# A change to a kernel

A Trainium2 kernel in raw Bass. Each change is traced through the code before it is run; then its result is given, and at the end why.

## The inputs

From the reference program:

~~~python
kernel_name = 'mk_xattn_ffn_d2_seqx_r8_c4bdf8'
~~~

The reference program's inputs, by name, type and shape:

~~~text
x: float32 [16, 64, 512]
ctx_4096: float32 [16, 64, 512]
mask_BxSxS2_ff0: float32 [16, 64, 64]
L0_xattn_wq: float32 [512, 4096]
L0_xattn_wk: float32 [512, 1024]
L0_xattn_wv: float32 [512, 1024]
L0_xattn_wo: float32 [4096, 512]
L0_ffn_w_gate: float32 [1376, 512]
L0_ffn_w_up: float32 [1376, 512]
L0_ffn_w_down: float32 [512, 1376]
L1_xattn_Wq: float32 [512, 4096]
L1_xattn_Wk: float32 [512, 1024]
L1_xattn_Wv: float32 [512, 1024]
L1_xattn_Wo: float32 [4096, 512]
L1_xattn_q_norm_w: float32 [128]
L1_xattn_k_norm_w: float32 [128]
L1_ffn_gamma: float32 [512]
L1_ffn_beta: float32 [512]
L1_ffn_w1: float32 [512, 512]
L1_ffn_b1: float32 [512]
L1_ffn_w3: float32 [512, 512]
L1_ffn_b3: float32 [512]
~~~

## The kernel

This version passes the check below. Parts that the changes do not touch are left out, as marked.

~~~python
from contextlib import ExitStack
import concourse.bass as bass
from concourse import mybir
F32 = mybir.dt.float32
F32R = mybir.dt.float32r
BF16 = mybir.dt.bfloat16
I32 = mybir.dt.int32
ACT = mybir.ActivationFunctionType
ALU = mybir.AluOpType
AX = mybir.AxisListType
P = 128
NB, S, DM = 16, 64, 512
TOK = NB * S
NT = TOK // P
KT = DM // P
HD = 128
NQ, NKV = 32, 8
GROUP = NQ // NKV
BANK = 512
HALF = TOK // BANK
NBH = NB // HALF
INTER = 1376
SM_SCALE = float(HD) ** -0.5
LN_EPS = 1e-5
RMS_EPS = 1e-6
ROUND = 1.5 * 2.0 ** 23
QMAX = 127.0
class Count:
    def __init__(self, sem, per=0, credit=0):
        self.sem, self.per, self.credit = sem, per, credit
    def start(self, eng):
        eng.sem_inc(self.sem, self.credit)
    def need(self, eng, it, n):
        assert n + self.credit > 0
        eng.wait_ge(self.sem, it * self.per + (self.credit + n))
class Chain:
    def __init__(self, eng, sem, per=0):
        self.eng, self.sem, self.per, self.n = eng, sem, per, 0
    def step(self, ins, it=0):
        self.n += 1
        ins.then_inc(self.sem, 1)
        self.eng.wait_ge(self.sem, it * self.per + self.n)
class State:
    pass
def split_product(eng, out, terms, first=True, last=True):
    n = 0
    for lhs_hi, lhs_lo, rhs_hi, rhs_lo in terms:
        for a, b in ((lhs_hi, rhs_hi), (lhs_lo, rhs_hi), (lhs_hi, rhs_lo)):
            ins = eng.matmul(out, a, b, start=(first and n == 0), stop=(last and n == 3 * len(terms) - 1))
            n += 1
    return ins
def raw(ap):
    return ap.bitcast(F32)
def columns(tile, together):
    if tile.shape[2] == TOK:
        return tile[:].rearrange("p k (w b s) -> p k w b s", b=NB, w=1)
    if together:
        return tile[:].rearrange("p k (b w s) -> p k w b s", b=NB, w=2)
    return tile[:].rearrange("p k (w b s) -> p k w b s", b=NB, w=2)
RAW_SLOTS = 4
C_K, C_V, C_Q, C_O = 0, 1, 2, 2 + GROUP
CHUNKS = 2 + 2 * GROUP
def need(eng, sem, n):
    if n > 0:
        eng.wait_ge(sem, n)
class AttentionWeights:
    def __init__(self, nc, st, scope, tag, wq, wk, wv, wo):
        self.raw = scope.enter_context(nc.sbuf_tensor(f"{tag}_w_raw", [P, RAW_SLOTS, BANK], F32))
        self.hi, self.lo = (scope.enter_context(nc.sbuf_tensor(f"{tag}_w_{n}", [P, CHUNKS, BANK], F32R))
# ... lines 70 to 82 left out
    def ready(self, g, chunk):
        return self.turn_of[g, chunk] + 1
    def load(self, eng, n):
        g, chunk = self.turns[n]
        slot = n % RAW_SLOTS
        dst = self.raw[:, slot]
        if chunk >= C_O:
            src = self.wo[:, g * GROUP + (chunk - C_O)]
        else:
            dst = dst.rearrange("p (k n) -> p k n", k=KT)
            src = self.qkv[C_Q][:, g * GROUP + (chunk - C_Q)] if chunk >= C_Q else self.qkv[chunk][:, g]
        need(eng, self.split, n - RAW_SLOTS + 1)
        eng.dma_start(dst, src).then_inc(self.landed[slot], 16)
    def round_chunk(self, eng, n):
        eng.wait_ge(self.landed[n % RAW_SLOTS], 16 * (n // RAW_SLOTS + 1))
        eng.activation(self.hi[:, self.turns[n][1]], self.raw[:, n % RAW_SLOTS], ACT.Copy).then_inc(self.rounded, 1)
    def split_chunk(self, eng, n):
        chunk = self.turns[n][1]
        eng.wait_ge(self.rounded, n + 1)
        eng.tensor_tensor(self.lo[:, chunk], self.raw[:, n % RAW_SLOTS], raw(self.hi[:, chunk]), ALU.subtract)\
           .then_inc(self.split, 1)
    def load_first(self, eng):
        for n in range(RAW_SLOTS):
            self.load(eng, n)
    def round_first(self, eng):
        for n in range(RAW_SLOTS):
            self.round_chunk(eng, n)
    def split_first(self, eng):
        for n in range(RAW_SLOTS):
            self.split_chunk(eng, n)
def load_inputs(nc, st, x, q_norm, k_norm, rope_cos, rope_sin, rope_cos_rows, rope_sin_rows):
    with ExitStack() as ctx:
        norm_w = ctx.enter_context(nc.sbuf_tensor("norm_w", [P, 2], F32))
        x_landed = [st.sem(f"x_landed{t}") for t in range(NT)]
        small_landed = st.sem("small_landed")
        consts, ident_zero = st.sem("consts"), st.sem("ident_zero")
# ... lines 119 to 121 left out
        def _(eng):
            for t in range(NT):
                eng.dma_start(st.x[:, t], x_rows[:, t]).then_inc(x_landed[t], 16)
        @block.gpsimd
        def _(eng):
            eng.memset(st.ident[:], 0.0).then_inc(ident_zero, 1)
            eng.memset(st.ones[:], 1.0).then_inc(consts, 1)
            eng.wait_ge(ident_zero, 1)
            eng.affine_select(out=st.ident[:], in_=st.ident[:], compare_op=ALU.not_equal, fill=1.0,
                              base=0, pattern=[[-1, P]], channel_multiplier=1).then_inc(consts, 1)
        @block.scalar
        def _(eng):
            eng.dma_start(norm_w[:, 0:1], q_norm.rearrange("(p a) -> p a", a=1)).then_inc(small_landed, 16)
            eng.dma_start(norm_w[:, 1:2], k_norm.rearrange("(p a) -> p a", a=1)).then_inc(small_landed, 16)
            eng.dma_start(st.rope_cos[:], rope_cos).then_inc(small_landed, 16)
            eng.dma_start(st.rope_sin[:], rope_sin).then_inc(small_landed, 16)
            eng.dma_start(st.rope_cos_rows[:], rope_cos_rows).then_inc(small_landed, 16)
            eng.dma_start(st.rope_sin_rows[:], rope_sin_rows).then_inc(small_landed, 16)
        @block.vector
        def _(eng):
            for t in range(NT):
                eng.wait_ge(x_landed[t], 16)
                eng.bn_stats(st.stats[:, t], st.x[:, t]).then_inc(st.stats_done, 1)
            eng.wait_ge(small_landed, 96)
            eng.scalar_tensor_tensor(st.qk_norm[:], norm_w[:, 0:1], SM_SCALE, norm_w[:, 1:2], ALU.mult, ALU.mult)\
               .then_inc(consts, 1)
RSQRT_SEED = float(0x5F3759DF)
RSQRT_STEPS = 10
def rsqrt(chain, eng, v, y, t, it=0):
    chain.step(eng.tensor_scalar(y.bitcast(I32), v.bitcast(I32), -0.5, RSQRT_SEED, ALU.mult, ALU.add), it)
    for n in range(3):
        chain.step(eng.tensor_tensor(t, y, y, ALU.mult), it)
        chain.step(eng.scalar_tensor_tensor(t, t, -0.5, v, ALU.mult, ALU.mult), it)
        last = eng.scalar_tensor_tensor(y, t, 1.5, y, ALU.add, ALU.mult)
        if n < 2:
            chain.step(last, it)
    return last
def norm_columns(nc, st, tag, weights, together=False, ctx_t=None):
    with ExitStack() as ctx:
        def sb(name, shape, dt=F32):
            return ctx.enter_context(nc.sbuf_tensor(f"{tag}_{name}", shape, dt))
        agg = sb("agg", [P, NT, 2])
        var, rstd, tmp = (sb(n, [P, NT]) for n in ("var", "rstd", "tmp"))
        xn = sb("xn", [P, 2, DM])
        cols = [ctx.enter_context(nc.psum_tensor(f"{tag}_cols{i}", [P, BANK], F32)) for i in range(4)]
# ... lines 167 to 175 left out
        def dest(tile, t):
            return columns(tile, together)[:, :, x_source, 2 * t:2 * t + 2, :]
        def ctx_dest(tile, k):
            return columns(tile, together)[:, k, 0]
        def ctx_src(k):
            return stage[:, k].rearrange("p (b s) -> p b s", b=NB)
        def src(t):
            return cols[t % 4][:].rearrange("p (k b s) -> p k b s", k=KT, b=2)
        def lower_ctx(eng, k):
            eng.wait_ge(ctx_rounded, k + 1)
            eng.tensor_tensor(ctx_dest(st.kv_lo, k), ctx_src(k), raw(ctx_dest(st.kv_hi, k)), ALU.subtract)\
               .then_inc(ctx_split, 1)
        @block.sync
        def _(eng):
            if ctx_t is not None:
                for k in range(KT):
                    eng.dma_start(stage[:, k], ctx_cols[:, k]).then_inc(ctx_landed[k], 16)
            weights.load_first(eng)
        @block.gpsimd
        def _(eng):
            if ctx_t is not None:
                for k in range(KT // 2):
                    lower_ctx(eng, k)
            weights.split_first(eng)
        @block.vector
        def _(eng):
            chain = Chain(eng, chained)
            def lower(t):
                eng.wait_ge(rounded, t + 1)
                eng.tensor_tensor(dest(st.kv_lo, t), src(t), raw(dest(st.kv_hi, t)), ALU.subtract).then_inc(drained, 1)
            for t in range(NT):
                ins = eng.bn_aggr(agg[:, t], st.stats[:, t])
            chain.step(ins)
            chain.step(eng.tensor_scalar(var[:], agg[:, :, 1], LN_EPS, None, ALU.add))
            chain.step(rsqrt(chain, eng, var[:], rstd[:], tmp[:]))
            def normalise(t):
                if t >= 2:
                    eng.wait_ge(turned, t - 1)
                eng.tensor_scalar(xn[:, t % 2], st.x[:, t], agg[:, t, 0:1], rstd[:, t:t + 1],
                                  ALU.subtract, ALU.mult).then_inc(xn_done, 1)
            normalise(0)
            normalise(1)
            for t in range(NT):
                if t + 2 < NT:
                    normalise(t + 2)
                lower(t)
                if ctx_t is not None and t >= NT - KT // 2:
                    lower_ctx(eng, KT // 2 + t - (NT - KT // 2))
        @block.scalar
        def _(eng):
            def round_columns(t):
                eng.wait_ge(turned, t + 1)
                eng.activation(dest(st.kv_hi, t), src(t), ACT.Copy).then_inc(rounded, 1)
            def round_ctx(k):
                eng.wait_ge(ctx_landed[k], 16)
                eng.activation(ctx_dest(st.kv_hi, k), ctx_src(k), ACT.Copy).then_inc(ctx_rounded, 1)
            for t in range(NT):
                round_columns(t)
                if ctx_t is not None and t < KT:
                    round_ctx(t)
                if t == NT // 2:
                    weights.round_first(eng)
        @block.tensor
        def _(eng):
            for t in range(NT):
                eng.wait_ge(xn_done, t + 1)
                if t >= 4:
                    eng.wait_ge(drained, t - 3)
                for k in range(KT):
                    last = eng.transpose(cols[t % 4][:, k * P:(k + 1) * P], xn[:, t % 2, k * P:(k + 1) * P],
                                         st.ident[:])
                last.then_inc(turned, 1)
class QuantFfn:
    ITEMS = [(l, t) for l in range(2) for t in range(NT)]
    FLIPS = [("w", 0, k) for k in range(KT)] + [("x", n) for n in range(7)] + [("w", 1, k) for k in range(KT)] + [
        ("x", n) for n in range(7, 16)]
    RING = 4
    LATE = (13, 15)
    def __init__(self, nc, st, scope, tag, gamma, beta, w1, b1, w3, b3, out):
        def sb(name, shape, dt=F32):
            return scope.enter_context(nc.sbuf_tensor(f"{tag}_{name}", shape, dt))
        def sem(name):
            return st.sem(f"{tag}_{name}")
# ... lines 259 to 263 left out
        def on_keys(name, shape, dt=F32):
            return scope.enter_context(nc.sbuf_tensor(f"{tag}_{name}", shape, dt, side="right"))
        self.y = on_keys("y", [P, NT, DM])
        self.w_raw = on_keys("w_raw", [P, 2, KT, DM])
        self.w_t, self.x_t = on_keys("w_t", [P, 2, KT, DM], BF16), on_keys("x_t", [P, self.RING, KT, P], BF16)
        self.diag, self.w_row = on_keys("diag", [P, 2, KT, P]), on_keys("w_row", [P, 2, DM])
        self.rows = {name: on_keys(name, [P, DM]) for name in self.row_sources}
        self.w_top, self.w_scale, self.w_inv = (sb(n, [P, 2, KT]) for n in ("w_top", "w_scale", "w_inv"))
        self.agg = sb("agg", [P, NT, 2])
        self.var, self.rstd, self.tmp, self.shift = (sb(n, [P, NT]) for n in ("var", "rstd", "tmp", "shift"))
        self.top, self.scale, self.inv = (sb(n, [P, len(self.ITEMS)]) for n in ("top", "scale", "inv"))
        self.rows_landed, self.out_landed = sem("rows_landed"), sem("out_landed")
        self.w_landed = [sem(f"w_landed{l}") for l in range(2)]
# ... lines 277 to 282 left out
        self.summed = [sem("summed"), sem("summed_late")]
    def share(self, banks, job_of, room, proj_full, proj_drained):
        self.proj, self.turned = banks
        self.job_of, self.room, self.proj_full, self.proj_drained = job_of, room, proj_full, proj_drained
    def load(self, eng):
        eng.dma_start(self.w_raw[:, 0], self.weights[0]).then_inc(self.w_landed[0], 16)
        for name, row in self.rows.items():
            eng.dma_start(row[:], self.row_sources[name].partition_broadcast(P)).then_inc(self.rows_landed, 16)
        eng.dma_start(self.w_raw[:, 1], self.weights[1]).then_inc(self.w_landed[1], 16)
    def store(self, eng):
        stored = [0, 0]
        for n in range(NT, 2 * NT):
            t, late = self.ITEMS[n][1], int(n in self.LATE)
            stored[late] += 1
            eng.wait_ge(self.summed[late], stored[late])
            eng.dma_start(self.out_rows[:, t], self.st.x[:, t]).then_inc(self.out_landed, 16)
        eng.wait_ge(self.out_landed, 16 * NT)
    def scale_weights(self, eng, chain, l):
        eng.wait_ge(self.w_landed[l], 16)
        chain.step(eng.tensor_reduce(self.w_top[:, l], self.w_raw[:, l], AX.X, ALU.max, apply_absolute_value=True))
        chain.step(eng.tensor_scalar(self.w_scale[:, l], self.w_top[:, l], 1.0 / QMAX, 1e-8, ALU.mult, ALU.max))
        eng.reciprocal(self.w_inv[:, l], self.w_scale[:, l]).then_inc(self.w_inverted, 1)
    def spread_scales(self, eng, l):
        eng.wait_ge(self.w_inverted, l + 1)
        for o in range(KT):
            ins = eng.activation(self.diag[:, l, o], self.st.ident[:], ACT.Copy, scale=self.w_scale[:, l, o:o + 1])
        ins.then_inc(self.diag_done, 1)
    def round_weights(self, eng, l):
        eng.wait_ge(self.w_inverted, l + 1)
        for o in range(KT):
            eng.tensor_scalar(self.w_raw[:, l, o], self.w_raw[:, l, o], self.w_inv[:, l, o:o + 1], ROUND, ALU.mult, ALU.add)\
               .then_inc(self.w_lined, 1)
    def turn_weights(self, eng, l):
        eng.wait_ge(self.w_lined, KT * (l + 1))
        for k in range(KT):
            flip = self.flip_of["w", l, k]
            need(eng, self.copied, flip - 1)
            for o in range(KT):
                last = eng.transpose(self.turned[flip % 2][:, o * P:(o + 1) * P], self.w_raw[:, l, o, k * P:(k + 1) * P],
                                     self.st.ident[:])
            last.then_inc(self.flipped, 1)
    def spread_weight_row(self, eng, l):
        job = self.job_of["row", l]
        eng.wait_ge(self.diag_done, l + 1)
        self.room(eng, job)
        for o in range(KT):
            last = eng.matmul(self.proj[job % 4][:, o * P:(o + 1) * P], self.st.ones[:], self.diag[:, l, o],
                              start=True, stop=True)
        last.then_inc(self.proj_full, 1)
    def copy_weights(self, eng, l):
        for k in range(KT):
            flip = self.flip_of["w", l, k]
            eng.wait_ge(self.flipped, flip + 1)
            eng.activation(self.w_t[:, l, k], self.turned[flip % 2][:], ACT.Copy, bias=-ROUND).then_inc(self.copied, 1)
    def copy_weight_row(self, eng, l):
        job = self.job_of["row", l]
        eng.wait_ge(self.proj_full, job + 1)
        eng.tensor_copy(self.w_row[:, l], self.proj[job % 4][:]).then_inc(self.proj_drained, 1)
    def take_stats(self, eng, t):
        eng.bn_stats(self.st.stats[:, t], self.st.x[:, t]).then_inc(self.stats_taken, 1)
    def scale_rows(self, eng, chain, h):
        some = slice(4 * h, 4 * h + 4)
        eng.wait_ge(self.stats_taken, 4 * h + 4)
        for t in range(4 * h, 4 * h + 4):
            ins = eng.bn_aggr(self.agg[:, t], self.st.stats[:, t])
        chain.step(ins)
        chain.step(eng.tensor_scalar(self.var[:, some], self.agg[:, some, 1], 1.0 + LN_EPS, LN_EPS * LN_EPS,
                                     ALU.mult, ALU.add))
        chain.step(rsqrt(chain, eng, self.var[:, some], self.rstd[:, some], self.tmp[:, some]))
        eng.scalar_tensor_tensor(self.shift[:, some], self.agg[:, some, 0], -1.0, self.rstd[:, some], ALU.mult, ALU.mult)\
           .then_inc(self.scaled, 1)
    def normalise(self, eng, t):
        eng.wait_ge(self.scaled, t // 4 + 1)
        eng.activation(self.y[:, t], self.st.x[:, t], ACT.Identity, bias=self.shift[:, t:t + 1],
                       scale=self.rstd[:, t:t + 1]).then_inc(self.normed, 1)
    def weigh(self, eng, t):
        if t == 0:
            eng.wait_ge(self.rows_landed, 64)
        eng.wait_ge(self.normed, t + 1)
        eng.tensor_tensor(self.y[:, t], self.y[:, t], self.rows["gamma"][:], ALU.mult).then_inc(self.weighted, 1)
    def base(self, eng, t):
        eng.wait_ge(self.normed, t + 1)
        eng.tensor_tensor(self.st.x[:, t], self.st.x[:, t], self.rows["b3"][:], ALU.add).then_inc(self.based, 1)
    def find_scale(self, eng, chain, n):
# ... lines 367 to 375 left out
        chain.step(eng.tensor_reduce(self.top[:, one], self.y[:, t], AX.X, ALU.max, apply_absolute_value=True))
        chain.step(eng.tensor_scalar(self.scale[:, one], self.top[:, one], 1.0 / QMAX, 1e-8, ALU.mult, ALU.max))
        eng.reciprocal(self.inv[:, one], self.scale[:, one]).then_inc(self.inverted, 1)
    def round(self, eng, n):
        l, t = self.ITEMS[n]
        eng.wait_ge(self.inverted, n + 1)
        eng.activation(self.y[:, t], self.y[:, t], ACT.Copy, scale=self.inv[:, n:n + 1], bias=ROUND).then_inc(self.lined, 1)
    def turn(self, eng, n):
        l, t = self.ITEMS[n]
        flip = self.flip_of["x", n]
        eng.wait_ge(self.lined, n + 1)
        need(eng, self.copied, flip - 1)
        for k in range(KT):
            last = eng.transpose(self.turned[flip % 2][:, k * P:(k + 1) * P], self.y[:, t, k * P:(k + 1) * P],
                                 self.st.ident[:])
        last.then_inc(self.flipped, 1)
    def copy(self, eng, n):
        flip = self.flip_of["x", n]
        eng.wait_ge(self.flipped, flip + 1)
        if n >= self.RING:
            eng.wait_ge(self.proj_full, self.job_of["x", n - self.RING] + 1)
        eng.activation(self.x_t[:, n % self.RING].rearrange("p k n -> p (k n)"), self.turned[flip % 2][:], ACT.Copy, bias=-ROUND)\
           .then_inc(self.copied, 1)
    def multiply(self, eng, n):
        l, t = self.ITEMS[n]
        job = self.job_of["x", n]
        eng.wait_ge(self.copied, max(self.flip_of["x", n], self.flip_of["w", l, KT - 1]) + 1)
        self.room(eng, job)
        for k in range(KT):
            last = eng.matmul(self.proj[job % 4][:], self.x_t[:, n % self.RING, k], self.w_t[:, l, k],
                              start=(k == 0), stop=(k == KT - 1))
        last.then_inc(self.proj_full, 1)
    def dequant(self, eng, n):
        l, t = self.ITEMS[n]
        job = self.job_of["x", n]
        eng.wait_ge(self.proj_full, job + 1)
        eng.wait_ge(self.proj_drained, self.job_of["row", l] + 1)
        eng.scalar_tensor_tensor(self.y[:, t], self.proj[job % 4][:], self.scale[:, n:n + 1], self.w_row[:, l],
                                 ALU.mult, ALU.mult).then_inc(self.proj_drained, 1)
    def bias(self, eng, n):
        l, t = self.ITEMS[n]
        eng.wait_ge(self.proj_drained, self.job_of["x", n] + 1)
        eng.tensor_tensor(self.y[:, t], self.y[:, t], self.rows["b1"][:], ALU.add).then_inc(self.biased, 1)
    def gelu(self, eng, n):
        l, t = self.ITEMS[n]
        eng.wait_ge(self.biased, t + 1)
        eng.activation(self.y[:, t], self.y[:, t], ACT.Gelu).then_inc(self.gelued, 1)
    def finish(self, eng, n):
        l, t = self.ITEMS[n]
        eng.wait_ge(self.proj_drained, self.job_of["x", n] + 1)
        eng.wait_ge(self.based, t + 1)
        eng.tensor_tensor(self.st.x[:, t], self.st.x[:, t], self.y[:, t], ALU.add)\
           .then_inc(self.summed[int(n in self.LATE)], 1)
def attention(nc, st, tag, rope, weights, mask=None, tail=None):
    KL = S if rope else 2 * S
    KVH = NBH * KL // (2 * P)
    TKH = NBH * KL // BANK
    SJ = TJ = TKH
    UNITS = 4 * NKV
    w_hi, w_lo, w_split = weights.hi, weights.lo, weights.split
    def filling(g, n):
        def keys(g, h):
            return [("kv", g, h, j) for j in range(KVH)]
        def outs(g, h):
            return [("out", g, h, t) for t in range(4)]
# ... lines 441 to 450 left out
    def number(*what):
        proj_job[what] = len(proj_job)
        if what[0] in ("kv", "q"):
            turn_job[what] = len(turn_job)
    def number_att(*what):
        att_job[what] = len(att_job)
        if what[0] != "out":
            turned_by[what] = len(turned_by)
# ... lines 459 to 486 left out
    def keys_after(u):
        g, n = divmod(u, 4)
        return (g, 1) if n == 1 else (g + 1, 0) if n == 3 and g + 1 < NKV else None
    with ExitStack() as ctx:
        def sb(name, shape, dt=F32):
            return ctx.enter_context(nc.sbuf_tensor(f"{tag}_{name}", shape, dt))
        def sem(name):
            return st.sem(f"{tag}_{name}")
# ... lines 495 to 510 left out
        proj = [ctx.enter_context(nc.psum_tensor(f"{tag}_proj{i}", [P, BANK], F32)) for i in range(4)]
        sco = [ctx.enter_context(nc.psum_tensor(f"{tag}_sco{i}", [P, BANK], F32)) for i in range(2)]
        att = [ctx.enter_context(nc.psum_tensor(f"{tag}_att{i}", [P, BANK], F32)) for i in range(2)]
# ... lines 514 to 526 left out
        def x_cols(tile, k, h):
            return columns(tile, not rope)[:, k, 1, NBH * h:NBH * (h + 1), :]
        def heads(ap):
            return ap.rearrange("p (k n) -> p k n", k=KT)
        def o_slice(tile, u, i):
            p, sel = u % 2, (slice(i, NBH, 2) if rope else slice(4 * i, 4 * i + 4))
            return tile[:, 2 * p:2 * p + 2, sel, :].rearrange("p g b s -> p b g s")
        def key_unit(g, h):
            return 4 * g + 2 * h
        def key_bank(g, h, i):
            return sco[(SJ * key_unit(g, h) + i) % 2]
        def att_bank(*what):
            return att[att_job[what] % 2]
        def att_room(*what):
            before = att_job[what] - 2
            kind = att_kind[before] if before >= 0 else None
            turned = turned_by[kind] + 1 if kind in turned_by else 0
            return turned, (2 * kind[1] + kind[2] + 1 if kind and kind[0] == "out" else 0)
        def room(eng, job):
            need(eng, proj_drained, job - 3)
        if tail:
            tail.share((proj, sco), proj_job, room, proj_full, proj_drained)
        def tile_of(h, j):
            return KVH * 2 * h + 2 * j
        @block.sync
        def _(eng):
            if rope:
                for g in range(2):
                    eng.dma_start(mask_sb[64 * g:64 * g + 64], mask.rearrange("b q k -> q b k")).then_inc(mask_landed, 16)
            for n in range(RAW_SLOTS, len(weights.turns)):
                weights.load(eng, n)
            if rope:
                eng.wait_ge(mask_landed, 32)
            if tail:
                eng.wait_ge(proj_full, proj_job["q", UNITS - 1, 1] + 1)
                tail.load(eng)
                tail.store(eng)
# ... lines 564 to 569 left out
                def both(tile, k):
                    return tile[:, C_K:C_V + 1, k * HD:(k + 1) * HD]
# ... lines 572 to 577 left out
            def q_job(u, a):
                g, h, chunk = u // 4, u % 4 // 2, C_Q + 2 * (u % 2) + a
                job = proj_job["q", u, a]
                eng.wait_ge(w_split, weights.ready(g, chunk))
                room(eng, job)
                split_product(eng, proj[job % 4][:], [
                    (heads(w_hi[:, chunk])[:, k], heads(w_lo[:, chunk])[:, k], x_cols(st.kv_hi, k, h), x_cols(st.kv_lo, k, h))
                    for k in range(KT)]).then_inc(proj_full, 1)
# ... lines 586 to 597 left out
            def turn_keys(g, h):
                need(eng, sco_drained, SJ * key_unit(g, h))
                for i in range(TKH):
                    if rope:
                        eng.wait_ge(rotated, turn_job["kv", g, h, KVH - 1] + 1)
                    else:
                        eng.wait_ge(k_scaled, TKH * (2 * g + h) + i + 1)
                    bank = key_bank(g, h, i)
                    for c in range(4):
                        last = eng.transpose(bank[:, c * P:(c + 1) * P], k_rows[:, 4 * i + c], st.ident[:])
                    last.then_inc(keys_full, 1)
# ... lines 609 to 667 left out
            def project(g, h, t, p):
                job = proj_job["out", g, h, t]
                eng.wait_ge(w_split, weights.ready(g, C_O + 2 * p + 1))
                eng.wait_ge(out_drained, 2 * (4 * g + 2 * h + p + 1))
                if p == 0:
                    room(eng, job)
                last = split_product(eng, proj[job % 4][:], [
                    (o_hi[:, a, 2 * t:2 * t + 2, :], o_lo[:, a, 2 * t:2 * t + 2, :], w_hi[:, C_O + a], w_lo[:, C_O + a])
                    for a in (2 * p, 2 * p + 1)], first=(p == 0), last=(p == 1))
                if p == 1:
                    last.then_inc(proj_full, 1)
            def fill_first(work):
                if work[0][0] == "kv":
                    kv_job(*work[0][1:])
                    return
                project(*work[0][1:], 0)
                project(*work[1][1:], 0)
                project(*work[0][1:], 1)
            def fill_rest(work):
                for i, what in enumerate(work[1:]):
                    if what[0] == "kv":
                        kv_job(*what[1:])
                        continue
                    if i:
                        project(*what[1:], 0)
                    project(*what[1:], 1)
# ... lines 694 to 807 left out
            def take_q(u, a):
                if rope:
                    return rope_q(u, a)
                job = proj_job["q", u, a]
                eng.wait_ge(q_squared, 2 * u + a + 1)
                eng.tensor_copy(q_cols[:, u % 4, :, a, :], proj[job % 4][:].rearrange("p (b s) -> p b s", s=S))\
                   .then_inc(proj_drained, 1)
            def q_means(u):
                if rope:
                    return
                job = proj_job["sum", u]
                eng.wait_ge(proj_full, job + 1)
                eng.tensor_scalar(q_mean[:, u % 2], proj[job % 4][:, 0:NBH], 1.0 / HD, RMS_EPS, ALU.mult, ALU.add)\
                   .then_inc(proj_drained, 1)
            def q_refine(u):
                if rope:
                    return
                eng.wait_ge(proj_drained, proj_job["sum", u] + 1)
                chain.step(rsqrt(chain, eng, q_mean[:, u % 2], q_rms[:, u % 2], q_tmp[:, u % 2]))
# ... lines 827 to 859 left out
            def out_low(u):
                for i in range(2):
                    eng.wait_ge(out_rounded, 2 * u + i + 1)
                    bank = att_bank("out", u, i)[:].rearrange("p (b g s) -> p b g s", g=2, s=S)
                    eng.tensor_tensor(o_slice(o_lo, u, i), bank, raw(o_slice(o_hi, u, i)), ALU.subtract)\
                       .then_inc(out_drained, 1)
            def add_out(g, h, t):
                job, row = proj_job["out", g, h, t], 4 * h + t
                eng.wait_ge(proj_full, job + 1)
                eng.tensor_tensor(st.x[:, row], proj[job % 4][:], st.x[:, row], ALU.add).then_inc(proj_drained, 1)
                if g == NKV - 1:
                    eng.wait_ge(proj_drained, job + 1)
                    if tail:
                        tail.take_stats(eng, row)
                    else:
                        eng.bn_stats(st.stats[:, row], st.x[:, row]).then_inc(st.stats_done, 1)
            def take(what):
                if what[0] == "out":
                    add_out(*what[1:])
                elif rope:
                    rope_k(*what[1:])
                else:
                    take_k(*what[1:])
# ... lines 883 to 955 left out
        def _(eng):
            def round_w(g, *chunks):
                if g == NKV:
                    return
                for chunk in chunks:
                    weights.round_chunk(eng, weights.turn_of[g, chunk])
            def copy_v(g, h, j):
                job, half, pair = proj_job["kv", g, h, j], 2 * g + h, tile_of(h, j)
                bank = proj[job % 4][:].rearrange("p (b w d) -> p b w d", b=2, w=2)
                eng.wait_ge(proj_full, job + 1)
                if not rope:
                    if j % 2 == 0:
                        need(eng, k_summed, 2 * half + j // 2 - 1)
                    eng.activation(k_squares[:, j // 2, 2 * (j % 2):2 * (j % 2) + 2], bank[:, :, 0], ACT.Square)
                eng.activation(v_rows[:, pair:pair + 2], bank[:, :, 1], ACT.Copy).then_inc(v_copied, 1)
            def square_q(u, a):
                if rope:
                    return
                job = proj_job["q", u, a]
                eng.wait_ge(proj_full, job + 1)
                eng.activation(squares[:, u % 2, :, a, :], proj[job % 4][:].rearrange("p (b s) -> p b s", s=S), ACT.Square)\
                   .then_inc(q_squared, 1)
            def copy_keys(g, h):
                for i in range(TKH):
                    eng.wait_ge(keys_full, TKH * (2 * g + h) + i + 1)
                    part = slice((TKH * h + i) * BANK, (TKH * h + i + 1) * BANK)
                    eng.activation(k_cols[:, part], key_bank(g, h, i)[:], ACT.Copy,
                                   scale=1.0 if rope else st.qk_norm[:, 0:1]).then_inc(keys_copied, 1)
            def exponentials(u):
                if rope:
# ... lines 986 to 989 left out
                for b in range(NBH):
                    i, c = b // (NBH // SJ), b % (NBH // SJ)
                    one = slice(b, b + 1)
                    ins = eng.activation(probs[:, u % 2, b], sco[(u * SJ + i) % 2][:, c * KL:(c + 1) * KL], ACT.Exp,
                                         bias=low[:, u % 2, one], scale=q_rms[:, u % 2, one],
                                         accum_out=total[:, u % 2, one])
                    if c == NBH // SJ - 1:
                        ins.then_inc(sco_drained, 1)
            def copy_turned(u):
                for i in range(TJ):
                    slot = u % 2 if rope else i
                    eng.wait_ge(att_full, att_job["turn", u, i] + 1)
                    eng.activation(probs_t[:, slot], att_bank("turn", u, i)[:], ACT.Copy).then_inc(turned_copied, 1)
            def round_out(u):
                for i in range(2):
                    eng.wait_ge(att_full, att_job["out", u, i] + 1)
                    bank = att_bank("out", u, i)[:].rearrange("p (b g s) -> p b g s", g=2, s=S)
                    if i == 0:
                        g, h = u // 4, u % 4 // 2
                        done = (g, 0) if h == 1 else (g - 1, 1)
                        if done[0] >= 0:
                            eng.wait_ge(proj_full, proj_job["out", *done, 3] + 1)
                    eng.activation(o_slice(o_hi, u, i), bank, ACT.Copy).then_inc(out_rounded, 1)
# ... lines 1013 to 1031 left out
                round_out(u)
                if n == 1:
                    round_w(g + 1, C_Q, C_Q + 1)
                if n == 0:
                    round_w(g, *range(C_O, C_O + GROUP))
            u = UNITS - 2
            exponentials(u)
            copy_turned(u)
            exponentials(u + 1)
            round_out(u)
            if not tail:
                copy_turned(u + 1)
                round_out(u + 1)
                return
            tail.spread_scales(eng, 0)
            copy_turned(u + 1)
            round_out(u + 1)
            tail.copy_weights(eng, 0)
            for t in range(4):
                tail.normalise(eng, t)
            tail.round(eng, 0)
            tail.round(eng, 1)
            tail.copy(eng, 0)
            tail.copy(eng, 1)
            for t in range(4, NT):
                tail.normalise(eng, t)
            tail.round(eng, 2)
            tail.round(eng, 3)
            tail.copy(eng, 2)
            tail.copy(eng, 3)
            for n in range(4, len(tail.ITEMS)):
                tail.round(eng, n)
                if n - 4 < NT:
                    tail.gelu(eng, n - 4)
                if n == 6:
                    tail.spread_scales(eng, 1)
                if n == 7:
                    tail.copy_weights(eng, 1)
                tail.copy(eng, n)
        @block.gpsimd
        def _(eng):
            def split_w(g, *chunks):
                if g == NKV:
                    return
                for chunk in chunks:
                    weights.split_chunk(eng, weights.turn_of[g, chunk])
            def rotate(*what):
                if not rope:
                    return
                r = turn_job[what]
                eng.wait_ge(proj_drained, proj_job[what] + 1)
                if what[0] == "kv":
                    j = what[3]
                    dst = k_rows[:, 2 * j:2 * j + 2].rearrange("p t d -> p (t d)")
                    a, b = turn_a[:, r % 2, 0:2 * HD], turn_b[:, r % 2, 0:2 * HD]
                else:
                    u, g = what[1:]
                    dst = q_cols[:, u % 4, :, g, :]
                    a, b = (t[:, r % 2].rearrange("p (b s) -> p b s", s=S) for t in (turn_a, turn_b))
                eng.tensor_tensor(dst, a, b, ALU.add).then_inc(rotated, 1)
            def scale_keys(g, h):
                if rope:
                    return
                eng.wait_ge(k_rooted, 2 * g + h + 1)
                for i in range(TKH):
                    rows = k_rows[:, 4 * i:4 * i + 4]
                    eng.tensor_tensor(rows, rows, k_rms[:, 4 * i:4 * i + 4].unsqueeze(2).broadcast_to([P, 4, HD]), ALU.mult)\
                       .then_inc(k_scaled, 1)
            def normalise(u):
                eng.wait_ge(inverted, u + 1)
                n = NBH if rope else NBH // 2
                eng.tensor_tensor(probs[:, u % 2, 0:n], probs[:, u % 2, 0:n],
                                  total[:, u % 2, 0:n].unsqueeze(2).broadcast_to([P, n, KL]), ALU.mult)\
                   .then_inc(normed, 1)
            for j in range(KVH):
                rotate("kv", 0, 0, j)
            split_w(0, C_Q + 2, C_Q + 3)
            scale_keys(0, 0)
            for u in range(2):
                rotate("q", u, 0), rotate("q", u, 1)
            for u in range(UNITS - 2):
                g, n = divmod(u, 4)
                work = [what for what in filling(g, n) if what[0] == "kv"]
                for what in work[:-1]:
                    rotate(*what)
                normalise(u)
                for what in work[-1:]:
                    rotate(*what)
                if keys_after(u):
                    scale_keys(*keys_after(u))
                if n == 2:
                    split_w(g + 1, C_K, C_V)
                rotate("q", u + 2, 0)
                if n == 2:
                    split_w(g + 1, C_Q + 2, C_Q + 3)
                if n == 1:
                    split_w(g + 1, C_Q, C_Q + 1)
                if n == 0:
                    split_w(g, C_O, C_O + 1)
                rotate("q", u + 2, 1)
                if n == 0:
                    split_w(g, C_O + 2, C_O + 3)
            normalise(UNITS - 2)
            if not tail:
                normalise(UNITS - 1)
                return
            normalise(UNITS - 1)
            tail.round_weights(eng, 0)
            for t in range(4):
                tail.weigh(eng, t)
            for t in range(4):
                tail.base(eng, t)
            tail.weigh(eng, 4)
            tail.weigh(eng, 5)
            tail.bias(eng, 0)
            tail.weigh(eng, 6)
            tail.bias(eng, 1)
            tail.weigh(eng, 7)
            tail.round_weights(eng, 1)
            tail.bias(eng, 2)
            tail.bias(eng, 3)
            for n in range(4, NT):
                tail.base(eng, n)
                tail.bias(eng, n)
            for n in range(NT, 2 * NT):
                if n not in tail.LATE:
                    tail.finish(eng, n)
CF = (INTER + P - 1) // P
WIDE = INTER // P
REST = INTER - WIDE * P
class FfnWeights:
    def __init__(self, nc, st, scope, tag, w_gate_t, w_up_t, w_down_t):
        self.raw = scope.enter_context(nc.sbuf_tensor(f"{tag}_w_raw", [P, 3, KT * P], F32))
        self.gu_hi, self.gu_lo = (scope.enter_context(nc.sbuf_tensor(f"{tag}_gu_{n}", [P, 2, 2, KT, P], F32R))
                                  for n in ("hi", "lo"))
        self.down_hi, self.down_lo = (scope.enter_context(nc.sbuf_tensor(f"{tag}_down_{n}", [P, CF, DM], F32R))
                                      for n in ("hi", "lo"))
        self.landed = [Count(st.sem(f"{tag}_landed{i}"), 16) for i in range(3)]
        self.rounded = Count(st.sem(f"{tag}_rounded"), 3)
        self.split = Count(st.sem(f"{tag}_split"), 3, 3)
        self.gate_up = [m.rearrange("(k p) i -> p k i", p=P) for m in (w_gate_t, w_up_t)]
        self.down = w_down_t
    def dest(self, i, m):
        return self.raw[0:m, 2] if i == 2 else self.raw[:, i].rearrange("p (k n) -> p k n", k=KT)[:, :, 0:m]
    def load(self, eng, i, c, m):
        part = slice(c * P, c * P + m) if isinstance(c, int) else bass.ds(c * P, m)
        src = self.down[part, :] if i == 2 else self.gate_up[i][:, :, part]
        eng.dma_start(self.dest(i, m), src).then_inc(self.landed[i].sem, 16)
    def part(self, gu, down, i, c, sub, m):
        if i < 2:
            return gu[:, sub, i, :, 0:m]
        return down[0:m, c, :] if isinstance(c, int) else down[0:m, bass.ds(c, 1), :].rearrange("p a n -> p (a n)")
    def round_chunk(self, eng, i, c, ahead, sub, m):
        self.landed[i].need(eng, c, 16 * (ahead + 1))
        eng.activation(self.part(self.gu_hi, self.down_hi, i, c + ahead, sub, m), self.dest(i, m), ACT.Copy)\
           .then_inc(self.rounded.sem, 1)
    def split_chunk(self, eng, i, c, ahead, sub, m):
        self.rounded.need(eng, c, 3 * ahead + i + 1)
        hi, lo = (self.part(gu, down, i, c + ahead, sub, m)
                  for gu, down in ((self.gu_hi, self.down_hi), (self.gu_lo, self.down_lo)))
        eng.tensor_tensor(lo, self.dest(i, m), raw(hi), ALU.subtract).then_inc(self.split.sem, 1)
    def load_first(self, eng):
        self.split.start(eng)
        for i in range(3):
            self.load(eng, i, 0, P)
    def round_first(self, eng):
        for i in range(3):
            self.round_chunk(eng, i, 0, 0, 0, P)
    def split_first(self, eng):
        for i in range(3):
            self.split_chunk(eng, i, 0, 0, 0, P)
def int_ffn(nc, st, tag, weights):
    QBITS = 128.0
    PAIRS = 2 * HALF
    with ExitStack() as ctx:
        def sb(name, shape, dt=F32):
            return ctx.enter_context(nc.sbuf_tensor(f"{tag}_{name}", shape, dt))
        hid = sb("hid", [P, CF, TOK], F32R)
        down_hi, down_lo, gu_hi, gu_lo = weights.down_hi, weights.down_lo, weights.gu_hi, weights.gu_lo
        act, val, mag, sign, rnd, over, flo = (
            sb(n, [P, 2, BANK]) for n in ("act", "val", "mag", "sign", "rnd", "over", "flo"))
        banks = [ctx.enter_context(nc.psum_tensor(f"{tag}_bank{i}", [P, BANK], F32)) for i in range(8)]
        def count(name, per, credit=0):
            return Count(st.sem(f"{tag}_{name}"), per, credit)
        split = weights.split
        pair_full = count("pair_full", HALF, 2 * HALF)
        pair_drained = count("pair_drained", HALF, PAIRS)
        gated = count("gated", HALF)
        measured = count("measured", HALF)
        floored = count("floored", HALF)
        signed = count("signed", HALF, HALF)
        clipped = count("clipped", HALF, HALF)
        primed = st.sem(f"{tag}_primed")
        out_full = st.sem(f"{tag}_out_full")
        out_measured, out_signed, out_added = (st.sem(f"{tag}_out_{n}") for n in ("measured", "signed", "added"))
        chained = st.sem(f"{tag}_chained")
        STEPS = 2 * HALF
        block = ctx.enter_context(nc.Block())
        def x_cols(tile, k, h):
            return tile[:, k, BANK * h:BANK * (h + 1)]
        def width(c):
            return P if c < WIDE else REST
        def chunk_passes(eng, body):
            passes = (WIDE - 1) // 2
            with eng.Fori(0, passes) as it2:
                for sub in range(2):
                    body(it2 * 2 + sub, sub, P, P)
            for c in range(2 * passes, CF):
                body(c, c % 2, width(c), width(c + 1) if c + 1 < CF else 0)
        def floor_steps(chain, eng, it, m, h):
            chain.step(eng.tensor_scalar(rnd[:m, h], mag[:m, h], QBITS, ROUND, ALU.min, ALU.add), it)
            chain.step(eng.scalar_tensor_tensor(over[:m, h], rnd[:m, h], ROUND, mag[:m, h], ALU.subtract, ALU.is_gt), it)
            return eng.scalar_tensor_tensor(flo[:m, h], rnd[:m, h], ROUND, over[:m, h], ALU.subtract, ALU.subtract)
        @block.sync
        def _(eng):
            def load_next(c, m):
                for i in range(3):
                    split.need(eng, c, i + 1)
                    weights.load(eng, i, c + 1, m)
            with eng.Fori(0, WIDE - 1) as c:
                load_next(c, P)
            load_next(WIDE - 1, REST)
        @block.scalar
        def _(eng):
            def body(c, sub, m, m_next):
                if m_next:
                    pair_full.need(eng, c, 0)
                    for i in range(3):
                        weights.round_chunk(eng, i, c, 1, 1 - sub, m_next)
                for h in range(HALF):
                    pair_full.need(eng, c, h + 1)
                    pair_drained.need(eng, c, h + 1 - HALF)
                    eng.activation(act[:m, h], banks[4 * sub + 2 * h][:m], ACT.Silu, scale=1.0 / QBITS).then_inc(gated.sem, 1)
                    pair_drained.need(eng, c, h + 1)
                    signed.need(eng, c, h + 1 - HALF)
                    eng.activation(mag[:m, h], val[:m, h], ACT.Abs)
                    eng.activation(sign[:m, h], val[:m, h], ACT.Sign).then_inc(measured.sem, 1)
            eng.activation(act[:, 0, 0:1], st.ones[:, 0:1], ACT.Silu).then_inc(primed, 1)
            eng.wait_ge(primed, 1)
            chunk_passes(eng, body)
            for t in range(NT):
                eng.wait_ge(out_full, t + 1)
                if t >= 2:
                    eng.wait_ge(out_signed, t - 1)
                eng.activation(mag[:, t % 2], banks[t][:], ACT.Abs, scale=QBITS)
                eng.activation(sign[:, t % 2], banks[t][:], ACT.Sign).then_inc(out_measured, 1)
        @block.gpsimd
        def _(eng):
            signed.start(eng)
            def body(c, sub, m, m_next):
                if m_next:
                    for i in range(3):
                        weights.split_chunk(eng, i, c, 1, 1 - sub, m_next)
                for h in range(HALF):
                    floored.need(eng, c, h + 1)
                    eng.tensor_tensor(val[:m, h], flo[:m, h], sign[:m, h], ALU.mult).then_inc(signed.sem, 1)
            chunk_passes(eng, body)
        @block.vector
        def _(eng):
            pair_drained.start(eng)
            clipped.start(eng)
            chain = Chain(eng, chained, STEPS)
            def body(c, sub, m, m_next):
                chain.n = 0
                def multiply(h):
                    gated.need(eng, c, h + 1)
                    clipped.need(eng, c, h + 1 - HALF)
                    eng.tensor_tensor(val[:m, h], banks[4 * sub + 2 * h + 1][:m], act[:m, h], ALU.mult)\
                       .then_inc(pair_drained.sem, 1)
                def floor(h):
                    measured.need(eng, c, h + 1)
                    floor_steps(chain, eng, c, m, h).then_inc(floored.sem, 1)
                def clip(h):
                    signed.need(eng, c, h + 1)
                    eng.tensor_scalar(hid[:m, c, h * BANK:(h + 1) * BANK], val[:m, h], -QBITS, QBITS - 1,
                                      ALU.max, ALU.min).then_inc(clipped.sem, 1)
                multiply(0)
                floor(0)
                multiply(1)
                clip(0)
                floor(1)
                clip(1)
            chunk_passes(eng, body)
            out_chain = Chain(eng, st.sem(f"{tag}_out_chained"))
            for t in range(NT):
                eng.wait_ge(out_measured, t + 1)
                out_chain.step(floor_steps(out_chain, eng, 0, P, t % 2))
                eng.tensor_tensor(val[:, t % 2], flo[:, t % 2], sign[:, t % 2], ALU.mult).then_inc(out_signed, 1)
                eng.wait_ge(out_signed, t + 1)
                eng.scalar_tensor_tensor(st.x[:, t], val[:, t % 2], QBITS - 1, st.x[:, t], ALU.min, ALU.add).then_inc(out_added, 1)
                eng.wait_ge(out_added, t + 1)
                eng.bn_stats(st.stats[:, t], st.x[:, t]).then_inc(st.stats_done, 1)
        @block.tensor
        def _(eng):
            pair_full.start(eng)
            def body(c, sub, m, m_next):
                split.need(eng, c, 2)
                for h in range(HALF):
                    pair_drained.need(eng, c, h + 1 - PAIRS)
                    for i in range(2):
                        last = split_product(eng, banks[4 * sub + 2 * h + i][:m], [
                            (gu_hi[:, sub, i, k, 0:m], gu_lo[:, sub, i, k, 0:m],
                             x_cols(st.kv_hi, k, h), x_cols(st.kv_lo, k, h))
                            for k in range(KT)])
                    last.then_inc(pair_full.sem, 1)
            chunk_passes(eng, body)
            clipped.need(eng, 0, CF * HALF)
            split.need(eng, 0, 3 * CF)
            for t in range(NT):
                for c in range(CF):
                    m = width(c)
                    for i, down in enumerate((down_hi, down_lo)):
                        last = eng.matmul(banks[t][:], hid[:m, c, t * P:(t + 1) * P], down[:m, c, :],
                                          start=(c == 0 and i == 0), stop=(c == CF - 1 and i == 1))
                last.then_inc(out_full, 1)
def build(nc, a, out):
    st = State()
    with ExitStack() as ctx:
        st.sem = lambda name: ctx.enter_context(nc.semaphore(name))
        def sb(name, shape, dt=F32):
            return ctx.enter_context(nc.sbuf_tensor(name, shape, dt))
        st.x = sb("x_rows", [P, NT, DM])
        st.ident, st.ones = sb("ident", [P, P]), sb("ones", [P, P])
        st.qk_norm = sb("qk_norm", [P, 1])
        st.stats = sb("stats", [P, NT, 6])
        st.stats_done = st.sem("stats_done")
        def columns_scope(tag, n, side="left"):
            scope = ExitStack()
            st.kv_hi, st.kv_lo = (scope.enter_context(nc.sbuf_tensor(f"{tag}_{part}", [P, KT, n], F32R, side=side))
                                  for part in ("hi", "lo"))
            return scope
        with columns_scope("kv0", 2 * TOK) as scope:
            st.rope_cos, st.rope_sin = (scope.enter_context(nc.sbuf_tensor(n, [P, S], F32)) for n in ("rope_cos", "rope_sin"))
            st.rope_cos_rows, st.rope_sin_rows = (
                scope.enter_context(nc.sbuf_tensor(n, [P, HD], F32)) for n in ("rope_cos_rows", "rope_sin_rows"))
            weights = AttentionWeights(nc, st, scope, "att0", a["wq0"], a["wk0"], a["wv0"], a["wo0"])
            load_inputs(nc, st, a["x"], a["q_norm"], a["k_norm"], a["rope_cos"], a["rope_sin"],
                        a["rope_cos_rows"], a["rope_sin_rows"])
            norm_columns(nc, st, "ln0", weights, ctx_t=a["ctx_t"])
            attention(nc, st, "att0", True, weights, a["mask"])
        with columns_scope("x1", TOK) as scope:
            weights = FfnWeights(nc, st, scope, "ffn0", a["gate_t"], a["up_t"], a["down_t"])
            norm_columns(nc, st, "ln1", weights)
            int_ffn(nc, st, "ffn0", weights)
        with ExitStack() as scope:
            with columns_scope("kv1", 2 * TOK, side="right"):
                weights = AttentionWeights(nc, st, scope, "att1", a["wq1"], a["wk1"], a["wv1"], a["wo1"])
                norm_columns(nc, st, "ln2", weights, together=True, ctx_t=a["ctx_t"])
            ffn = QuantFfn(nc, st, scope, "ffn1", a["gamma"], a["beta"], a["w1"], a["b1"], a["w3"], a["b3"], out)
            attention(nc, st, "att1", False, weights, tail=ffn)
LAYOUT = [
    ("x", "x", False), ("mask", "mask_BxSxS2_ff0", False),
    ("wq0", "L0_xattn_wq", False), ("wk0", "L0_xattn_wk", False), ("wv0", "L0_xattn_wv", False), ("wo0", "L0_xattn_wo", False),
    ("gate_t", "L0_ffn_w_gate", True), ("up_t", "L0_ffn_w_up", True), ("down_t", "L0_ffn_w_down", True),
    ("wq1", "L1_xattn_Wq", False), ("wk1", "L1_xattn_Wk", False), ("wv1", "L1_xattn_Wv", False), ("wo1", "L1_xattn_Wo", False),
    ("q_norm", "L1_xattn_q_norm_w", False), ("k_norm", "L1_xattn_k_norm_w", False),
    ("gamma", "L1_ffn_gamma", False), ("beta", "L1_ffn_beta", False),
    ("w1", "L1_ffn_w1", False), ("b1", "L1_ffn_b1", False), ("w3", "L1_ffn_w3", False), ("b3", "L1_ffn_b3", False),
]
def kernel(**inputs):
    import numpy as np
    import concourse.bacc as bacc
    from concourse.bass_utils import run_bass_kernel_spmd
    arrays = {}
    for name, given, turn in LAYOUT:
        a = np.asarray(inputs[given])
        arrays[name] = np.ascontiguousarray(a.T if turn else a)
    arrays["ctx_t"] = np.ascontiguousarray(np.asarray(inputs["ctx_4096"]).reshape(TOK, DM).T)
    inv_freq = (np.float32(1.0) / np.float32(10000.0) ** (np.arange(0, HD, 2, dtype=np.float32) / np.float32(HD))).astype(np.float32)
    ang = (np.arange(S, dtype=np.float32)[None, :] * inv_freq[:, None]).astype(np.float32)
    arrays["rope_cos"] = np.concatenate([np.cos(ang), np.cos(ang)]).astype(np.float32)
    arrays["rope_sin"] = np.concatenate([np.sin(ang), -np.sin(ang)]).astype(np.float32)
    arrays["rope_cos_rows"] = np.ascontiguousarray(np.tile(arrays["rope_cos"].T, (2, 1)))
    arrays["rope_sin_rows"] = np.ascontiguousarray(np.tile(np.concatenate([-np.sin(ang), np.sin(ang)]).astype(np.float32).T, (2, 1)))
    nc = bacc.Bacc("TRN2", target_bir_lowering=False, num_devices=1)
    aps = {n: nc.dram_tensor(f"in_{n}", v.shape, mybir.dt.from_np(v.dtype), kind="ExternalInput").ap()
           for n, v in arrays.items()}
    out = nc.dram_tensor("out_0", (NB, S, DM), F32, kind="ExternalOutput").ap()
    build(nc, aps, out)
    r = run_bass_kernel_spmd(nc, [{f"in_{n}": v for n, v in arrays.items()}], core_ids=[0])
    return r.results[0]["out_0"]
~~~

## The check

Each version is built for the chip and then run in the instruction-level simulator with its race detector on. The run must end, and the outputs must be finite and agree with the reference within bounds. A version can fail by a data race, a semaphore race, a deadlock, NaN or inf, wrong values, a read of memory that it has not written, or a refusal by the build. The simulator fills memory that was never written with NaN and refuses most reads of bytes that still belong to an earlier tile.

## Change 1, to the kernel above

~~~diff
--- before.py
+++ after.py
@@ -1229,6 +1229,8 @@
         block = ctx.enter_context(nc.Block())
         def x_cols(tile, k, h):
             return tile[:, k, BANK * h:BANK * (h + 1)]
+        def out_bank(t):
+            return banks[(t + 4) % 8]
         def width(c):
             return P if c < WIDE else REST
         def chunk_passes(eng, body):
@@ -1271,10 +1273,12 @@
             chunk_passes(eng, body)
             for t in range(NT):
                 eng.wait_ge(out_full, t + 1)
+                if t == 1:
+                    signed.need(eng, 0, CF * HALF)
                 if t >= 2:
                     eng.wait_ge(out_signed, t - 1)
-                eng.activation(mag[:, t % 2], banks[t][:], ACT.Abs, scale=QBITS)
-                eng.activation(sign[:, t % 2], banks[t][:], ACT.Sign).then_inc(out_measured, 1)
+                eng.activation(mag[:, t % 2], out_bank(t)[:], ACT.Abs, scale=QBITS)
+                eng.activation(sign[:, t % 2], out_bank(t)[:], ACT.Sign).then_inc(out_measured, 1)
         @block.gpsimd
         def _(eng):
             signed.start(eng)
@@ -1335,13 +1339,14 @@
                             for k in range(KT)])
                     last.then_inc(pair_full.sem, 1)
             chunk_passes(eng, body)
-            clipped.need(eng, 0, CF * HALF)
             split.need(eng, 0, 3 * CF)
             for t in range(NT):
+                if t % (NT // HALF) == 0:
+                    clipped.need(eng, 0, CF * HALF - 1 + t // (NT // HALF))
                 for c in range(CF):
                     m = width(c)
                     for i, down in enumerate((down_hi, down_lo)):
-                        last = eng.matmul(banks[t][:], hid[:m, c, t * P:(t + 1) * P], down[:m, c, :],
+                        last = eng.matmul(out_bank(t)[:], hid[:m, c, t * P:(t + 1) * P], down[:m, c, :],
                                           start=(c == 0 and i == 0), stop=(c == CF - 1 and i == 1))
                 last.then_inc(out_full, 1)
 def build(nc, a, out):
~~~

### Trace

1. The diff, hunk by hunk.
 - `out_bank(t)` is new and returns `banks[(t + 4) % 8]`, one of the eight existing PSUM tiles.
 - Scalar output loop: at `t == 1` it adds `signed.need(eng, 0, CF * HALF)`. Both activations read `out_bank(t)` instead of `banks[t]`, still writing `mag[:, t % 2]` and `sign[:, t % 2]`.
 - Tensor output phase: the wait for `clipped` at `CF * HALF` before the loop goes. Inside the loop, when `t % (NT // HALF) == 0`, there is a wait for `CF * HALF - 1 + t // (NT // HALF)`.
 - The output matmul writes `out_bank(t)`.

2. Constants. TOK = 1024, NT = 8, BANK = 512, HALF = 2, INTER = 1376, WIDE = 10, REST = 96, CF = 11. `passes` is 4, so the device loop covers c = 0..7 and the static tail covers c = 8 (sub 0), c = 9 (sub 1) and c = 10 (sub 0, m = 96, m_next 0). Chunk c writes `banks[4 * sub + 2 * h + i]`: c = 9 uses banks 4..7 and c = 10 uses banks 0..3. `out_bank` gives 4, 5, 6, 7 for t = 0..3 and 0, 1, 2, 3 for t = 4..7. Each bank is used once, and all indices are in range.

3. Semaphore values. `NT // HALF` is 4, so the new tensor waits fall at t = 0 and t = 4. `clipped` has credit 2. At t = 0 n is 21, a wait for 23; at t = 4 n is 22, a wait for 24. Increments: 2 from `start` plus 11 chunks times 2 clips is 24. So 23 means every clip up to `clip(0)` of c = 10, and 24 means all of them. All come from the vector engine, in one order, so a value has a single meaning. `signed` has credit 2 and 22 products, all from gpsimd; the scalar wait is for 24, its full final value. Both waits can be met.

4. Is `hid` written before the early matmuls read it? For t = 0..3 the stationary operand is `hid[:m, c, t * P:(t + 1) * P]`, columns 0..511. `clip(h)` writes columns `h * BANK:(h + 1) * BANK`, so half 0 of all eleven chunks is complete at 23. Only `clip(1)` of c = 10 may still be writing `hid[:96, 10, 512:1024]`, which is disjoint. At t = 4 the columns start at 512 and the wait for 24 covers them; t = 7 ends at 1024. The down weights are still guarded by `split.need(eng, 0, 3 * CF)`: 3 + 33 = 36, against 3 credit, 3 first splits and 30 in the chunks.

5. Can the matmul at t = 0 meet a reader of banks 4..7? Their last readers are in c = 9: the scalar Silu on banks 4 and 6, the vector `multiply` on 5 and 7. `multiply` runs after `gated.need(eng, c, h + 1)`, hence after the Silu. Then `pair_drained` precedes the scalar Abs, `measured` precedes `floor`, `floored` precedes the gpsimd product, and `signed` precedes `clip`. Both c = 9 clips are in the count of 23, so all four reads are finished. This chain goes by semaphores from end to end.

6. While t = 0..3 run, what may still be active? `floor(1)`, the gpsimd product and `clip(1)` of c = 10. `multiply(1)` of c = 10 stands before `clip(0)` in vector order. Even if any part of c = 10 were still reading PSUM, it would be on banks 0..3. The Trainium skill's PSUM page says a collision needs the same bank and quadrant; these are different banks. At t = 4 bank 0 is reused after 24, which includes the c = 10 clips and therefore every reader of banks 0..3. Each output group begins with `start=(c == 0 and i == 0)` in its own bank, so no group clears another's bits.

7. Removing the full wait also removes an implied order for the scalar scratch. At t = 0 scalar writes `mag[:, 0]` and `sign[:, 0]`. Who last read them? `floor(0)` of c = 10 read mag slot 0, and gpsimd read sign slot 0. `clip(0)` follows `signed.need(eng, c, h + 1)`, so the count 23 includes both. `out_full` at 1 carries that to scalar.

8. At t = 1 scalar writes slot 1. `out_full` at 2 promises only 23, and `floor(1)` and the gpsimd product of c = 10 could still be reading slot 1. The added wait for `signed` at 24 is exactly the c = 10, h = 1 product; it ran after `floored`, which ends the chain steps reading `mag[:, 1]`. So slot 1 is free. From t = 2 the existing `out_signed` wait applies: t - 1 = 1 at t = 2 frees slot 0, 2 at t = 3 frees slot 1.

9. The vector engine's own scratch lost the same implied order. At t = 0 it writes `rnd`, `over`, `flo`, `val` in slot 0; readers were `floor(0)`, gpsimd, scalar's Abs and Sign and `clip(0)`, all inside the count that led to `out_measured` at 1. At t = 1 it writes slot 1. Its own wait for `signed` in `clip(1)` covers gpsimd's read of `flo[:, 1]` and `sign[:, 1]`, and floor's reads of `rnd` and `over`.

10. The remaining question is `val[:, 1]`: `clip(1)` of c = 10 reads it, and the t = 1 product overwrites it on the same engine. `out_full` no longer implies that clip. Between them stand all t = 0 steps: `out_chain.step(...)` three times, then waits on `out_signed` and `out_added`, each on the completion of vector instructions issued after `clip(1)`. The vector queue is strict FIFO by the TensorE page of the Trainium skill, and the VectorE page says the pipe drains before a following instruction starts. A waited-for later instruction therefore lies beyond the clip's reads. The passing scalar code uses the same property: Abs has no increment, and `measured` is on the following Sign. Closed by the t = 0 `out_chain.step`.

11. Can the new waits lock? Tensor at t = 0 has finished c = 10, so `pair_full` is complete. Scalar finishes its c = 10 body before its output loop; vector and gpsimd need nothing from the output phase to finish c = 10. Scalar at t = 1 waits for gpsimd's last product, whose `measured` input scalar issued earlier. Vector reaches its output loop after `clip(1)` and then waits for `out_measured` at 1, which needs only count 23. No cycle.

12. Operands: scalar may read PSUM, matmul writes PSUM, and shapes are unchanged at [128, 512] fp32. No memory is added. Each `out_bank(t)` is written by t's matmuls before `out_full` reaches t + 1, under the same function on both engines.

13. Weighing. No fault was found. The riskiest new access is the scalar write of `mag[:, 1]` and `sign[:, 1]` at t = 1, closed by `signed.need(eng, 0, CF * HALF)`; next is the early write into banks 4..7, closed by the c = 9 clips inside the wait for 23. The same-engine reuse of `val[:, 1]` leaves a small residue of doubt. The forecast is a pass.

Verdict before the run: it passes the check (chance of passing: 94 in 100).

### Result

The version passed the check. It also gave the right result on a Trainium2 chip.

## Why change 1 passed

A near version failed with a data race:

~~~text
RaceCondition: Single-core race (core 0)
WRITE(ffn0_mag) without proper synchronization with prior op READ(ffn0_mag) which is DVE instruction #773, but this WRITE is only synchronized with DVE instructions through #771.
[cut]
~~~

From that version to this one:

~~~diff
--- before.py
+++ after.py
@@ -1274,4 +1274,6 @@
             for t in range(NT):
                 eng.wait_ge(out_full, t + 1)
+                if t == 1:
+                    signed.need(eng, 0, CF * HALF)
                 if t >= 2:
                     eng.wait_ge(out_signed, t - 1)
~~~

The place most exposed is scratch slot 1 in the scalar output loop. The new wait for t = 0 asks `clipped` for 21 plus credit 2, so 23: every clip through `clip(0)` of c = 10. The order for `out_full` at 2 therefore says nothing about `floor(1)` of c = 10, whose first two steps read `mag[:m, 1]`, nor about gpsimd's read of `sign[:m, 1]`. At t = 1 scalar overwrites both.

`signed.need(eng, 0, CF * HALF)` closes this. It waits for 24, which is 2 credit plus 22 products. The last product follows `floored`, raised by the third floor step, and `Chain` waits for the two steps before it.

The near version lacks only this wait. Its message names a WRITE of `ffn0_mag`, a prior READ by DVE #773, and synchronisation through #771 only. Likely #771 is `clip(0)` and #773 the `ALU.is_gt` step of `floor(1)`; the message names no code line. Before change 1, the tensor wait for `CF * HALF` gave the order.

The rule comes from code and message: an engine that overwrites what another engine reads needs a wait that covers the reader's completion. The near version on a chip: not run.

The trace in hindsight. Step 8 decided it: `out_full` at 2 promises only 23, and the added wait for 24 frees slot 1. The near version's message shows exactly that hazard. The counts 23, 24 and 36 and the bank lists recount correctly. Step 6's list of what may still be active is short by two: scalar's own Abs and Sign of c = 10, h = 1 follow `multiply(1)` and are not covered by 23. They read `val`, not PSUM, and stand before the output loop in scalar's order, so the step's conclusion holds.

Step 10 overstates one thing: "the pipe drains before a following instruction starts". The Trainium skill's VectorE page adds that a next op that is not held starts earlier, and that the DRAIN is no data-visibility fence. What carries `val[:, 1]` is strict FIFO with the completed t = 0 waits standing between `clip(1)` and the overwrite. The simulator's pass settles the race detector's view of it; the chip run gave the right result but proves no order.

To carry over. When a full wait before a phase is split so that part of the phase starts earlier, list every scratch slot the phase overwrites and find, for each slot, the wait that still covers its last readers, on another engine or on the same one.
